# A change to a kernel

A Trainium2 kernel in Tile for eight cores. Each change is traced through the code before it is run; then its result is given, and at the end why.

## The inputs

From the reference program:

~~~python
kernel_name = 'mk_adj_preln_d2_adj_r2_7979e3'
~~~

The reference program's inputs, by name, type and shape, before any split over the cores:

~~~text
x: bfloat16 [16, 512, 384]
adj: bfloat16 [16, 512, 512]
L0_gnn_W_left: bfloat16 [2, 384, 384]
L0_gnn_W_right: bfloat16 [2, 384, 384]
L0_gnn_W_lin: bfloat16 [2, 384, 384]
L0_gnn_b_lin: bfloat16 [2, 384]
L0_gnn_ln_a: bfloat16 [2, 384]
L0_gnn_ln_b: bfloat16 [2, 384]
L1_gnn_W_left: bfloat16 [384, 384]
L1_gnn_b_left: bfloat16 [384]
L1_gnn_W_self: bfloat16 [384, 384]
L1_gnn_b_self: bfloat16 [384]
L1_gnn_W_right: bfloat16 [384, 384]
L1_gnn_b_right: bfloat16 [384]
L1_gnn_gamma: bfloat16 [384]
L1_gnn_beta: bfloat16 [384]
~~~

## The kernel

This version passes the check below.

~~~python
import contextlib
import concourse.bass as bass
import concourse.tile as tile
from concourse import mybir
from concourse.libnrt import PhysicalAddress, get_dma_mask_from_physical, logical_to_physical_core_id
F32 = mybir.dt.float32
BF16 = mybir.dt.bfloat16
U16 = mybir.dt.uint16
U32 = mybir.dt.uint32
ALU = mybir.AluOpType
ACT = mybir.ActivationFunctionType
AX = mybir.AxisListType
ET = mybir.EngineType
P = 128
S = 512
H = 384
NB = 2
IB = S // P
WARM = 13
START = ([[0], [1], [2], [3]], [[0, 1], [2, 3]])
HB = H // P
SCALE = 1.0 / float(H) ** 0.5
CORES = ("core_a", "core_b", "hbm")
def input_shard_spec():
    return {"x": (CORES, None, None), "adj": (CORES, None, None)}
ENGINES = ("pe", "act", "dve", "pool", "link", "store")
LAT_FROM = {"pe": 200, "act": 160, "dve": 150, "pool": 110, "link": 0, "store": 0, "dma": 0, None: 0}
class V:
    def __init__(self, pool, shape, dt, name, tag=None, bufs=None):
        self.args = (pool, shape, dt, name, tag, bufs)
        self.tag = tag
        self.t = None
        self.left = 0
        self.live = False
    def __call__(self):
        if self.t is None:
            pool, shape, dt, name, tag, bufs = self.args
            kw = {} if tag is None else {"tag": tag}
            if bufs is not None:
                kw["bufs"] = bufs
            self.t = pool.tile(shape, dt, name=name, **kw)
        return self.t
    def __getitem__(self, idx):
        return self()[idx]
class Op:
    __slots__ = ("seq", "alts", "deps", "users", "bonus", "vs", "eng", "start", "end", "rank", "nleft", "skip", "fn", "name", "grp")
class Sched:
    def __init__(self, caps):
        self.ops = []
        self.writer = {}
        self.readers = {}
        self.caps = caps
        self.bonus = 0
        self.grp = None
    def add(self, name, alts, r=(), w=(), at=None, skip=None):
        op = Op()
        op.seq, op.alts, op.name, op.skip = len(self.ops), alts, name, skip
        op.bonus, op.eng, op.start, op.grp = self.bonus, None, None, self.grp
        op.end = at
        deps, vs = {}, {}
        for k in r:
            if k in self.writer:
                deps[self.writer[k].seq] = self.writer[k]
        for k in w:
            if k in self.writer:
                deps[self.writer[k].seq] = self.writer[k]
            for q in self.readers.get(k, ()):
                deps[q.seq] = q
        for k in r:
            self.readers.setdefault(k, []).append(op)
        for k in w:
            self.writer[k] = op
            self.readers[k] = []
        for k in list(r) + list(w):
            v = k[0] if isinstance(k, tuple) else k
            if isinstance(v, V) and v.tag is not None:
                vs[id(v)] = v
        op.deps = [d for q, d in deps.items() if q != op.seq]
        op.vs = list(vs.values())
        op.users = []
        for d in op.deps:
            d.users.append(op)
        self.ops.append(op)
        return op
    def run(self, noise=lambda op: 0.0):
        ops = self.ops
        for op in ops:
            if op.alts:
                op.eng = op.start = op.end = None
            for v in op.vs:
                v.left, v.live = 0, False
        for op in ops:
            for v in op.vs:
                v.left += 1
        for op in reversed(ops):
            dur = op.alts[0][1] if op.alts else 0
            lat = LAT_FROM[op.alts[0][0]] if op.alts else 0
            op.rank = dur + max((u.rank - u.bonus + lat for u in op.users), default=0) + op.bonus
            op.nleft = len(op.deps)
        for op in ops:
            op.rank += noise(op)
        free = {e: 0.0 for e in ENGINES}
        live = {}
        frees = []
        pool = []
        order = []
        done = 0
        def ready_at(op, eng):
            t = 0.0
            for d in op.deps:
                lat = LAT_FROM[d.eng]
                if d.eng == eng:
                    lat = {"pe": 0, "act": 90, "dve": 125, "pool": 60}.get(eng, 0)
                t = max(t, d.end + lat)
            return t
        def finish(op):
            nonlocal done
            stack = [op]
            while stack:
                o = stack.pop()
                done += 1
                for v in o.vs:
                    v.left -= 1
                    if v.left == 0 and v.live:
                        frees.append((o.end, v.tag))
                for u in o.users:
                    u.nleft -= 1
                    if u.nleft == 0:
                        if u.skip is not None and u.skip():
                            u.end = max(d.end for d in u.deps)
                            u.eng = u.deps[0].eng
                            stack.append(u)
                        else:
                            pool.append((u, {a[0]: ready_at(u, a[0]) for a in u.alts}))
        for op in ops:
            if not op.alts:
                op.eng = "dma"
        for op in ops:
            if not op.alts:
                finish(op)
            elif not op.deps:
                pool.append((op, {a[0]: 0.0 for a in op.alts}))
        running = []
        t = 0.0
        total = len(ops)
        while done < total:
            for op in [o for o in running if o.end <= t]:
                running.remove(op)
                finish(op)
            for f in [f for f in frees if f[0] <= t]:
                frees.remove(f)
                live[f[1]] -= 1
            progress = True
            while progress:
                progress = False
                for e in ENGINES:
                    if free[e] > t:
                        continue
                    best = None
                    for op, ra in pool:
                        if e not in ra or ra[e] > t or (best is not None and op.rank <= best.rank):
                            continue
                        need = {}
                        for v in op.vs:
                            if not v.live:
                                need[v.tag] = need.get(v.tag, 0) + 1
                        if any(live.get(g, 0) + n > self.caps[g] for g, n in need.items()):
                            continue
                        if len(op.alts) > 1:
                            mine = t + next(a[1] for a in op.alts if a[0] == e)
                            worse = False
                            for a in op.alts:
                                if a[0] != e:
                                    back = sum(min(x[1] for x in o.alts if x[0] == a[0]) for o, rb in pool
                                               if a[0] in rb and rb[a[0]] <= t and o.rank > op.rank)
                                    if max(free[a[0]], t, ra[a[0]]) + back + a[1] < mine:
                                        worse = True
                            if worse:
                                continue
                        best = op
                    if best is None:
                        continue
                    alt = next(a for a in best.alts if a[0] == e)
                    dur = alt[1]
                    if e == "pe":
                        dur *= 0.82 if t < 10000 else 1.0
                    best.eng, best.start, best.end, best.fn = e, t, t + dur, alt[2]
                    free[e] = best.end
                    for v in best.vs:
                        if not v.live:
                            v.live = True
                            live[v.tag] = live.get(v.tag, 0) + 1
                    pool[:] = [x for x in pool if x[0] is not best]
                    running.append(best)
                    order.append(best)
                    progress = True
            nxt = [o.end for o in running] + [f[0] for f in frees] + [x for _, ra in pool for x in ra.values()] + list(free.values())
            nxt = [x for x in nxt if x > t]
            if not nxt:
                if done >= total:
                    break
                raise RuntimeError("schedule stuck at " + ", ".join(o.name for o, _ in pool))
            t = min(nxt)
        order.sort(key=lambda o: (o.start, o.seq))
        return order
KIND = {'T': -4502, 'bna': 49, 'd': 320, 'dT': 4518, 'hrelu': 3186, 'load': 2549, 'max': 1984, 'pmc': -6366, 'pp': 1143, 'rc': -1840, 'sel': 291, 'sq': 4135, 'u': -633, 'udev': 1664, 've': -9797, 'xadd': -2724, 'z': 2141, 'zs': 1578}
STAGE = {(0, 1): 12470, (1, 1): 2629, (2, 0): -10149, (2, 1): -6441}
def pe_ns(*cols):
    return sum(c / 1.95 + 2.0 for c in cols)
def kernel(tc, ins, outs):
    nc = tc.nc
    out = outs[0]
    with contextlib.ExitStack() as st:
        cst = st.enter_context(tc.tile_pool(name="cst", bufs=1))
        wk = st.enter_context(tc.tile_pool(name="wk", bufs=2))
        sm = st.enter_context(tc.tile_pool(name="sm", bufs=8))
        ps = st.enter_context(tc.tile_pool(name="ps", bufs=8, space=bass.MemoryType.PSUM))
        NP = NB * IB
        land = [cst.tile([P, 7, H], BF16, name=f"land{k}") for k in range(NP)]
        cc = st.enter_context(tc.collective(replica_groups=[list(range(8))], shared_outs=[t[:] for t in land], sems=NP + 1))
        caps = {"bank": 8, "hT": 4, "hv0": 2, "hv1": 2, "hv2": 2, "ud": 2, "t": 4, "e": 4, "a": 8, "z": 6, "t1": 3, "t2": 3,
                "T3": 8, "hb": 3, "junk": 2}
        sch = Sched(caps)
        add = sch.add
        def W(shape, name, tag, dt=BF16):
            return V(wk, shape, dt, name, tag, caps[tag])
        def bank(shape, dt, name):
            return V(ps, shape, dt, name, "bank")
        def small(n, name):
            return V(sm, [P, n], F32, name, None, 12)
        ones = cst.tile([P, P], BF16, name="ones")
        nc.vector.memset(ones[:], 1.0)
        mhalf = cst.tile([P, 2], F32, name="mhalf")
        nc.vector.memset(mhalf[:], -0.5)
        half = cst.tile([P, 1], F32, name="half")
        nc.vector.memset(half[:], 0.5)
        one1 = cst.tile([P, 1], BF16, name="one1")
        nc.vector.memset(one1[:], 1.0)
        ab = cst.tile([P, P], BF16, name="ab")
        nc.gpsimd.memset(ab[:], 0.0)
        warm = cst.tile([P, S], BF16, name="warm")
        nc.vector.memset(warm[:], 0.0)
        wps = ps.tile([P, S], F32, name="wps", tag="bank")
        for _ in range(WARM):
            nc.tensor.matmul(wps[:], lhsT=warm[:, 0:P], rhs=warm[:], start=True, stop=True)
        clock = [1.3]
        def arrive(key, nbytes):
            clock[0] += nbytes / 330e3
            add("load", [], w=[key], at=(clock[0] + 0.95) * 1e3)
        def load(t, src, key, nbytes):
            nc.sync.dma_start(out=t, in_=src)
            arrive(key, nbytes)
        def load_x(b):
            t = cst.tile([P, IB, H], BF16, name=f"x{b}")
            for hf in range(2):
                load(t[:, 2 * hf:2 * hf + 2, :], ins["x"][b, 2 * hf * P:(2 * hf + 2) * P].rearrange("(i p) h -> p i h", p=P), ("x", b, hf), 196608)
            return t
        def load_adj(b):
            t = cst.tile([P, IB, S], BF16, name=f"adj{b}")
            load(t[:], ins["adj"][b].rearrange("(i p) j -> p i j", p=P), ("adj", b), 524288)
            return t
        def load_w(ap, name):
            t = cst.tile([P, HB, H], BF16, name=name)
            load(t[:], ap.rearrange("(o p) h -> p o h", p=P), name, 294912)
            return t
        def load_row(ap, name):
            t = cst.tile([P, H], BF16, name=name)
            load(t[:], ap.unsqueeze(0).broadcast_to([P, H]), name, 98304)
            return t
        xs = [None] * NB
        adj = [None] * NB
        Wl, Wr, Wn = [None] * 2, [None] * 2, [None] * 2
        blin = [None] * 2
        xs[0] = load_x(0)
        adj[0] = load_adj(0)
        Wr[0] = load_w(ins["L0_gnn_W_right"][0], "wr0")
        Wl[0] = load_w(ins["L0_gnn_W_left"][0], "wl0")
        xs[1] = load_x(1)
        Wn[0] = load_w(ins["L0_gnn_W_lin"][0], "wn0")
        blin[0] = load_row(ins["L0_gnn_b_lin"][0], "blin0")
        nc.sync.dma_start(out=ab[0:HB, :], in_=ins["L0_gnn_ln_a"][0].rearrange("(k p) -> k p", p=P))
        nc.sync.dma_start(out=ab[HB:2 * HB, :], in_=ins["L0_gnn_ln_b"][0].rearrange("(k p) -> k p", p=P))
        arrive("ab", 16384)
        adj[1] = load_adj(1)
        Wr[1] = load_w(ins["L0_gnn_W_right"][1], "wr1")
        Wl[1] = load_w(ins["L0_gnn_W_left"][1], "wl1")
        Wn[1] = load_w(ins["L0_gnn_W_lin"][1], "wn1")
        blin[1] = load_row(ins["L0_gnn_b_lin"][1], "blin1")
        b1 = load_row(ins["L0_gnn_ln_b"][1], "b1")
        a1 = load_row(ins["L0_gnn_ln_a"][1], "a1")
        Wv = [load_w(ins[f"L1_gnn_W_{n}"], f"wv{q}") for q, n in enumerate(("left", "self", "right"))]
        bv = [load_row(ins[f"L1_gnn_b_{n}"][:], f"bv{q}") for q, n in enumerate(("left", "self", "right"))]
        gam = load_row(ins["L1_gnn_gamma"][:], "gam")
        bet = load_row(ins["L1_gnn_beta"][:], "bet")
        m3 = cst.tile([P, 3, P], BF16, name="m3")
        nc.gpsimd.affine_select(out=m3[:, 1, :], in_=ones[:], pattern=[[-1, P]], compare_op=ALU.is_equal, fill=0.0, base=0, channel_multiplier=1)
        nc.gpsimd.affine_select(out=m3[:, 2, :], in_=ones[:], pattern=[[1, P]], compare_op=ALU.is_gt, fill=0.0, base=0, channel_multiplier=-1)
        nc.gpsimd.affine_select(out=m3[:, 0, :], in_=ones[:], pattern=[[-1, P]], compare_op=ALU.is_gt, fill=0.0, base=0, channel_multiplier=1)
        ident = m3[:, 1, :]
        mlt = m3[:, 2, :]
        mlt32 = cst.tile([P, P], U32, name="mlt32")
        nc.vector.tensor_copy(out=mlt32[:], in_=mlt)
        xb = [cst.tile([P, IB, H], BF16, name=f"xb{b}") for b in range(NB)]
        x1b = [cst.tile([P, IB, H], BF16, name=f"x1b{b}") for b in range(NB)]
        adjT = [cst.tile([P, IB, S], BF16, name=f"adjT{b}") for b in range(NB)]
        Pm = [cst.tile([P, IB, S], BF16, name=f"pm{b}") for b in range(NB)]
        WnT = [cst.tile([P, HB, H], BF16, name=f"wnT{l}") for l in range(2)]
        WvT = [cst.tile([P, HB, H], BF16, name=f"wvT{n}") for n in range(3)]
        lnc = cst.tile([P, 2 * HB], F32, name="lnc")
        nb1 = cst.tile([P, H], BF16, name="nb1")
        nbet = cst.tile([P, H], BF16, name="nbet")
        def pe(name, cols, fn, r, w):
            add(name, [("pe", pe_ns(*cols), fn)], r, w)
        def tt(name, o, a, b, op, r, w, n=H, pool=True):
            def f(eng):
                return lambda: eng.tensor_tensor(out=o(), in0=a(), in1=b(), op=op)
            alts = [("dve", 67 + n / 1.92, f(nc.vector))]
            if pool:
                alts.append(("pool", 100 + 2 * n, f(nc.gpsimd)))
            add(name, alts, r, w)
        def copy_evac(name, o, a, n, r, w, dve2x=False):
            add(name, [("act", 53 + n / 1.2, lambda: nc.scalar.copy(out=o(), in_=a())),
                       ("dve", 68 + n / (1.92 if dve2x else 0.96), lambda: nc.vector.tensor_copy(out=o(), in_=a()))], r, w)
        def ln_block_stats(src, key, i, mv, q):
            s6 = small(6, "s6")
            add("bn", [("dve", 470, lambda: nc.vector.bn_stats(out=s6[:], in_=src[:, i, :]))], [key], [s6])
            add("bna", [("dve", 76, lambda: nc.vector.bn_aggr(out=mv()[:, 2 * q:2 * q + 2], in_=s6[:]))], [s6], [(mv, q)])
        def ln_norm(src, keys, idx):
            n = len(idx)
            mv = small(2 * n, "mv")
            for q, i in enumerate(idx):
                ln_block_stats(src, keys[q], i, mv, q)
            ve, r = small(n, "ve"), small(n, "r")
            add("ve", [("dve", 70, lambda: nc.vector.tensor_scalar(out=ve[:], in0=mv()[:].rearrange("p (q t) -> p q t", t=2)[:, :, 1], scalar1=1e-5, scalar2=None, op0=ALU.add))],
                [(mv, q) for q in range(n)], [ve])
            add("pow", [("pool", 350 + 157 * n, lambda: nc.gpsimd.tensor_tensor(out=r[:], in0=ve[:], in1=mhalf[:, 0:n], op=ALU.pow))], [ve], [r])
            zz = []
            for q, i in enumerate(idx):
                z = W([P, H], "z", "z")
                add("z", [("dve", 290, lambda z=z, q=q, i=i: nc.vector.tensor_scalar(out=z[:], in0=src[:, i, :], scalar1=mv()[:, 2 * q:2 * q + 1], scalar2=r[:, q:q + 1], op0=ALU.subtract, op1=ALU.mult))],
                    [keys[q], (mv, q), r], [z])
                zz.append(z)
            return zz
        def flip(zz, hT, idx, affine):
            n = len(idx)
            tr = bank([P, HB, n * P], BF16, "tr")
            def f():
                for q in range(n):
                    for k in range(HB):
                        nc.tensor.transpose(out=tr[:, k, q * P:(q + 1) * P], in_=zz[q][:, k * P:(k + 1) * P], identity=ident)
            pe("flip", [P] * (HB * n), f, zz, [tr])
            cs = slice(idx[0] * P, (idx[-1] + 1) * P)
            if affine:
                for k in range(HB):
                    add("hrelu", [("act", 55 + 186 + n * P / 1.2, lambda k=k: nc.scalar.activation(out=hT[:, k, cs], in_=tr[:, k, :], func=ACT.Relu, scale=lnc[:, k:k + 1], bias=lnc[:, HB + k:HB + k + 1]))],
                        [tr, "lnc"], [(hT, k, i) for i in idx])
            else:
                add("hrelu", [("dve", 68 + n * H / 1.92, lambda: nc.vector.tensor_scalar(out=hT[:, :, cs], in0=tr[:], scalar1=0.0, scalar2=None, op0=ALU.max)),
                              ("act", 53 + n * H / 1.2, lambda: nc.scalar.activation(out=hT[:, :, cs], in_=tr[:], func=ACT.Relu))],
                    [tr], [(hT, k, i) for i in idx for k in range(HB)])
        def hkeys(hT, idx=range(IB)):
            return [(hT, k, i) for i in idx for k in range(HB)]
        def centred_wT(w, wkey, t, tkey):
            mp = bank([P, HB], F32, "mp")
            def f():
                for k in range(HB):
                    for o in range(HB):
                        nc.tensor.matmul(mp[:, k:k + 1], lhsT=w[:, o, k * P:(k + 1) * P], rhs=one1[:], start=(o == 0), stop=(o == HB - 1))
            pe("mp", [30] * 9, f, [wkey], [mp])
            mn = small(HB, "mn")
            add("mn", [("dve", 68, lambda: nc.vector.tensor_scalar(out=mn[:], in0=mp[:], scalar1=-1.0 / H, scalar2=None, op0=ALU.mult))], [mp], [mn])
            for k in range(HB):
                p = bank([P, H], BF16, "wtr")
                def f2(k=k, p=p):
                    for o in range(HB):
                        nc.tensor.transpose(out=p[:, o * P:(o + 1) * P], in_=w[:, o, k * P:(k + 1) * P], identity=ident)
                pe("wtr", [P] * HB, f2, [wkey], [p])
                add("wev", [("dve", 325, lambda k=k, p=p: nc.vector.tensor_scalar(out=t[:, k, :], in0=p[:], scalar1=mn[:, k:k + 1], scalar2=None, op0=ALU.add)),
                            ("act", 464, lambda k=k, p=p: nc.scalar.activation(out=t[:, k, :], in_=p[:], func=ACT.Identity, bias=mn[:, k:k + 1]))],
                    [p, mn], [(tkey, k)])
        def centred_row(row, key, name):
            t = row
            junk = W([P, H], "junk", "junk")
            sb = small(1, "sb")
            add("rsum", [("act", 510, lambda: nc.scalar.activation(out=junk[:], in_=row[:], func=ACT.Identity, scale=-1.0 / H, accum_out=sb[:]))], [key], [junk, sb])
            add("rcen", [("dve", 229, lambda: nc.vector.tensor_scalar(out=t[:], in0=row[:], scalar1=sb[:], scalar2=None, op0=ALU.add))], [sb], [key, name])
            return t
        def negated(row, key, t, name):
            add("neg", [("pool", 1132, lambda: nc.gpsimd.tensor_scalar(out=t[:], in0=row[:], scalar1=-1.0, scalar2=None, op0=ALU.mult))], [key], [name])
        def prep_adj(b):
            aT, pm = adjT[b], Pm[b]
            for j in range(IB):
                p = bank([P, S], BF16, "atr")
                def f(j=j, p=p):
                    for i in range(IB):
                        nc.tensor.transpose(out=p[:, i * P:(i + 1) * P], in_=adj[b][:, i, j * P:(j + 1) * P], identity=ident)
                pe("atr", [P] * IB, f, [("adj", b)], [p])
                copy_evac("aTev", lambda j=j: aT[:, j, :], lambda p=p: p[:], S, [p], [("adjT", b, j)], dve2x=True)
                def cp(o, a, n, r, w):
                    add("pmc", [("pool", 90 + n / 1.4, lambda: nc.gpsimd.tensor_copy(out=o(), in_=a())),
                                ("dve", 65 + n / 3.84, lambda: nc.vector.tensor_copy(out=o(), in_=a())),
                                ("act", 93 + n / 1.2, lambda: nc.scalar.copy(out=o(), in_=a()))], r, w)
                cp(lambda j=j: pm[:, j, 0:(j + 1) * P], lambda j=j: aT[:, j, 0:(j + 1) * P], (j + 1) * P, [("adjT", b, j)], [("pm", b, j, 0)])
                if j < IB - 1:
                    cp(lambda j=j: pm[:, j, (j + 1) * P:], lambda j=j: adj[b][:, j, (j + 1) * P:], (IB - 1 - j) * P, [("adj", b)], [("pm", b, j, 1)])
                add("pmd", [("dve", 202, lambda j=j: nc.vector.copy_predicated(out=pm[:, j, j * P:(j + 1) * P], mask=mlt.bitcast(U16), data=adj[b][:, j, j * P:(j + 1) * P]))],
                    [("adj", b)], [("pm", b, j, 0)])
        def sumsq(c):
            junk = W([P, H], "junk", "junk")
            ss = small(1, "ss")
            add("sq", [("act", 464, lambda: nc.scalar.activation(out=junk[:], in_=c[:, 0:H], func=ACT.Square, accum_out=ss[:]))], [c], [junk, ss])
            return ss
        def scaled(c, r):
            z = W([P, H], "z", "z")
            add("zs", [("act", 464, lambda: nc.scalar.activation(out=z[:], in_=c[:, 0:H], func=ACT.Identity, scale=r[:])),
                       ("dve", 525, lambda: nc.vector.tensor_scalar(out=z[:], in0=c[:, 0:H], scalar1=r[:], scalar2=None, op0=ALU.mult))], [c, r], [z])
            return z
        def affine_relu_add(z, a, akey, nb, nbkey, xpb, xkey):
            t1, t2 = W([P, H], "t1", "t1"), W([P, H], "t2", "t2")
            tt("t1", lambda: t1[:], lambda: z[:], lambda: a[:], ALU.mult, [z, akey], [t1])
            tt("t2", lambda: t2[:], lambda: t1[:], lambda: nb[:], ALU.max, [t1, nbkey], [t2], pool=False)
            tt("xadd", lambda: xpb, lambda: t2[:], lambda: xpb, ALU.add, [t2, xkey], [xkey])
        def proj_row(h, wT, wkey, brow, bkey, t, j):
            p = bank([P, H], F32, "hvp")
            def f():
                for k in range(HB):
                    nc.tensor.matmul(p[:], lhsT=h[:, k, j * P:(j + 1) * P], rhs=wT[:, k, :], start=(k == 0), stop=(k == HB - 1))
            pe("hvp", [H] * HB, f, hkeys(h, [j]) + [(wkey, k) for k in range(HB)] + [(t, "one")], [p])
            hb = W([P, H], "hb", "hb")
            o1 = add("hvev", [("dve", 470, lambda: nc.vector.tensor_tensor(out=t[:, j, 0:H], in0=p[:], in1=brow[:], op=ALU.add)),
                              ("act", 372, lambda: nc.scalar.copy(out=hb[:], in_=p[:]))], [p, bkey], [hb, (t, j)])
            add("hvadd", [("pool", 865, lambda: nc.gpsimd.tensor_tensor(out=t[:, j, 0:H], in0=hb[:], in1=brow[:], op=ALU.add))], [hb, bkey], [(t, j)],
                skip=lambda: o1.eng == "dve")
        def ones_col(t, h):
            add("one", [("pool", 40, lambda: nc.gpsimd.memset(t[:, :, H:H + 1], 1.0))], hkeys(h), [(t, "one")])
        def l0_layer(l, b, h):
            hl = W([P, IB, H + 1], "hl", "hv0")
            ones_col(hl, h)
            pj = []
            for w, wkey, nm in ((Wr[l], f"wr{l}", "hv2"), (Wl[l], f"wl{l}", "hv1")):
                t = W([P, HB, S], nm, nm)
                for k in range(HB):
                    p = bank([P, S], F32, "pp")
                    def f(w=w, k=k, p=p):
                        for o in range(HB):
                            nc.tensor.matmul(p[:], lhsT=w[:, o, k * P:(k + 1) * P], rhs=h[:, o, :], start=(o == 0), stop=(o == HB - 1))
                    pe("pp", [S] * HB, f, hkeys(h) + [wkey, (t, "slot")], [p])
                    copy_evac("ppev", lambda t=t, k=k: t[:, k, :], lambda p=p: p[:], S, [p], [(t, k)])
                pj.append(t)
            pR, pL = pj
            udp = bank([P, IB, P], F32, "udp")
            def fd():
                for j in range(IB):
                    js = slice(j * P, (j + 1) * P)
                    for k in range(HB):
                        nc.tensor.matmul(udp[:, j, :], lhsT=h[:, k, js], rhs=pR[:, k, js], start=(k == 0), stop=(k == HB - 1))
            pe("udp", [P] * (IB * HB), fd, hkeys(h) + [(pR, k) for k in range(HB)], [udp])
            ud = W([P, IB, P], "ud", "ud", F32)
            copy_evac("udev", lambda: ud[:], lambda: udp[:], S, [udp], [ud])
            at = []
            for j in range(IB):
                js = slice(j * P, (j + 1) * P)
                u = bank([P, S], F32, "u")
                def f(j=j, js=js, u=u):
                    for k in range(HB):
                        nc.tensor.matmul(u[:, 0:(j + 1) * P], lhsT=h[:, k, js], rhs=pL[:, k, 0:(j + 1) * P], start=(k == 0), stop=(k == HB - 1))
                    if j < IB - 1:
                        for k in range(HB):
                            nc.tensor.matmul(u[:, (j + 1) * P:], lhsT=h[:, k, js], rhs=pR[:, k, (j + 1) * P:], start=(k == 0), stop=(k == HB - 1))
                pe("u", [S] * HB, f, hkeys(h) + [(q, k) for k in range(HB) for q in (pL, pR)], [u])
                add("sel", [("dve", 202, lambda u=u, js=js, j=j: nc.vector.copy_predicated(out=u[:, js], mask=mlt32[:], data=ud[:, j, :]))], [ud], [u])
                t = W([P, S], "t", "t", F32)
                add("t", [("dve", 602, lambda t=t, u=u, j=j: nc.vector.tensor_tensor(out=t[:], in0=u[:], in1=Pm[b][:, j, :], op=ALU.mult))],
                    [u, ("pm", b, j, 0), ("pm", b, j, 1)], [t])
                e = W([P, S], "e", "e")
                add("exp", [("act", 520, lambda t=t, e=e: nc.scalar.activation(out=e[:], in_=t[:], func=ACT.Exp, scale=SCALE))], [t], [e])
                a = W([P, S], "a", "a")
                tt("a", lambda a=a: a[:], lambda e=e: e[:], lambda j=j: adjT[b][:, j, :], ALU.mult, [e, ("adjT", b, j)], [a], n=S)
                at.append(a)
            for j in range(IB):
                proj_row(h, WnT[l], ("wnT", l), blinc[l], f"blinc{l}", hl, j)
            hn = W([P, HB, S], "hn", "hT")
            zz = []
            for i in range(IB):
                c = bank([P, H + 1], F32, "c")
                def f(i=i, c=c):
                    for j in range(IB):
                        nc.tensor.matmul(c[:], lhsT=at[j][:, i * P:(i + 1) * P], rhs=hl[:, j, :], start=(j == 0), stop=(j == IB - 1))
                pe("c", [H + 1] * IB, f, at + [(hl, j) for j in range(IB)] + [(hl, "one")], [c])
                ss = sumsq(c)
                es, sd, dn, r = small(1, "es"), small(1, "sd"), small(1, "dn"), small(1, "r")
                add("es", [("dve", 66, lambda c=c, es=es: nc.vector.tensor_scalar(out=es[:], in0=c[:, H:H + 1], scalar1=1e-10, scalar2=1e-3, op0=ALU.add, op1=ALU.mult))], [c], [es])
                add("pow", [("pool", 505, lambda ss=ss, sd=sd: nc.gpsimd.tensor_tensor(out=sd[:], in0=ss[:], in1=half[:], op=ALU.pow))], [ss], [sd])
                add("dn", [("dve", 70, lambda dn=dn, sd=sd, es=es: nc.vector.scalar_tensor_tensor(out=dn[:], in0=sd[:], scalar=(H - 1.0) ** -0.5, in1=es[:], op0=ALU.mult, op1=ALU.add))], [sd, es], [dn])
                add("rc", [("dve", 75, lambda r=r, dn=dn: nc.vector.reciprocal(out=r[:], in_=dn[:]))], [dn], [r])
                z = scaled(c, r)
                if l == 0:
                    zz.append(z)
                else:
                    affine_relu_add(z, a1, "a1", nb1, "nb1", xb[b][:, i, :], ("xb", b, i))
                if i % 2 == 1:
                    idx = [i - 1, i]
                    if l == 1:
                        zz = ln_norm(xb[b], [("xb", b, q) for q in idx], idx)
                    flip(zz, hn, idx, l == 0)
                    zz = []
            if l == 1:
                for i in range(IB):
                    tt("x1b", lambda i=i: x1b[b][:, i, :], lambda i=i: xb[b][:, i, :], lambda: bet[:], ALU.add, [("xb", b, i), "bet"], [("x1b", b, i)])
            return hn
        def l1_layer(b, h):
            Ts, T3s, Zs = [], [], []
            for i in range(IB):
                isl = slice(i * P, (i + 1) * P)
                u = bank([P, S], F32, "u")
                def f(u=u, isl=isl):
                    for k in range(HB):
                        nc.tensor.matmul(u[:], lhsT=h[:, k, isl], rhs=h[:, k, :], start=(k == 0), stop=(k == HB - 1))
                pe("u1", [S] * HB, f, hkeys(h), [u])
                m, nm, Z = small(1, "m"), small(1, "nm"), small(1, "Z")
                add("max", [("dve", 600, lambda u=u, m=m: nc.vector.reduce_max(out=m[:], in_=u[:], axis=AX.X))], [u], [m])
                add("nm", [("dve", 70, lambda m=m, nm=nm: nc.vector.tensor_scalar(out=nm[:], in0=m[:], scalar1=-SCALE, scalar2=None, op0=ALU.mult))], [m], [nm])
                e = W([P, S], "e", "e")
                add("exp1", [("act", 664, lambda u=u, nm=nm, e=e, Z=Z: nc.scalar.activation(out=e[:], in_=u[:], func=ACT.Exp, scale=SCALE, bias=nm[:], accum_out=Z[:]))], [u, nm], [e, Z])
                d = W([P, S], "d", "t")
                tt("d", lambda d=d: d[:], lambda e=e: e[:], lambda i=i: adj[b][:, i, :], ALU.mult, [e], [d], n=S)
                dT = bank([P, S], BF16, "dT")
                def f2(d=d, dT=dT):
                    for j in range(IB):
                        nc.tensor.transpose(out=dT[:, j * P:(j + 1) * P], in_=d[:, j * P:(j + 1) * P], identity=ident)
                pe("dT", [P] * IB, f2, [d], [dT])
                T, T3 = W([P, S], "T", "a"), W([P, 3, P], "T3", "T3")
                copy_evac("T", lambda T=T: T[:], lambda dT=dT: dT[:], S, [dT], [T], dve2x=True)
                tt("T3", lambda T3=T3: T3[:], lambda T=T, isl=isl: T[:, isl].unsqueeze(1).broadcast_to([P, 3, P]), lambda: m3[:], ALU.mult, [T], [T3])
                Ts.append(T)
                T3s.append(T3)
                Zs.append(Z)
            hv = []
            for n in range(3):
                t = W([P, IB, H + 1], f"hv{n}", f"hv{n}")
                ones_col(t, h)
                for j in range(IB):
                    proj_row(h, WvT[n], ("wvT", n), bvc[n], f"bvc{n}", t, j)
                hv.append(t)
            for i in range(IB):
                T, T3, Z = Ts[i], T3s[i], Zs[i]
                c = bank([P, H + 1], F32, "c")
                def f(i=i, T=T, T3=T3, c=c):
                    mm = [(T[:, j * P:(j + 1) * P], hv[0 if j > i else 2][:, j, :]) for j in range(IB) if j != i]
                    mm += [(T3[:, n, :], hv[n][:, i, :]) for n in range(3)]
                    for q, (lt, rh) in enumerate(mm):
                        nc.tensor.matmul(c[:], lhsT=lt, rhs=rh, start=(q == 0), stop=(q == len(mm) - 1))
                pe("c1", [H + 1] * 6, f, [T, T3] + [(hv[0 if j > i else 2], j) for j in range(IB) if j != i] + [(hv[n], i) for n in range(3)] + [(hv[n], "one") for n in range(3)], [c])
                ss = sumsq(c)
                sp, q2, ve, r = small(1, "sp"), small(1, "q2"), small(1, "ve"), small(1, "r")
                add("sp", [("dve", 70, lambda sp=sp, Z=Z, c=c: nc.vector.scalar_tensor_tensor(out=sp[:], in0=Z[:], scalar=1e-10, in1=c[:, H:H + 1], op0=ALU.mult, op1=ALU.add))], [Z, c], [sp])
                add("q2", [("dve", 70, lambda sp=sp, q2=q2: nc.vector.scalar_tensor_tensor(out=q2[:], in0=sp[:], scalar=1e-12, in1=sp[:], op0=ALU.mult, op1=ALU.mult))], [sp], [q2])
                add("ve", [("dve", 70, lambda ve=ve, ss=ss, q2=q2: nc.vector.scalar_tensor_tensor(out=ve[:], in0=ss[:], scalar=1.0 / H, in1=q2[:], op0=ALU.mult, op1=ALU.add))], [ss, q2], [ve])
                add("pow", [("pool", 505, lambda r=r, ve=ve: nc.gpsimd.tensor_tensor(out=r[:], in0=ve[:], in1=mhalf[:, 0:1], op=ALU.pow))], [ve], [r])
                z = scaled(c, r)
                affine_relu_add(z, gam, "gam", nbet, "nbet", x1b[b][:, i, :], ("x1b", b, i))
                o = add("send", [("pool", 700, lambda k=b * IB + i: send(k))], [("x1b", b, i)], [("sent", b, i)])
                o.name = ("send", b * IB + i)
                k = b * IB + i
                add("link", [("link", 1900, None)], [("sent", b, i)], [("landed", k)])
                add("fly", [("store", 2300, None)], [("landed", k), ("stored", k - 1)], [("stored", k)])
        first, last = [True], [None]
        def send(k):
            src = x1b[k // IB][:, k % IB, :]
            for arm in tc.SwitchCoreId([ET.Pool, ET.SP], n=256):
                me = arm.logical % 8
                base = arm.logical - me
                ph0 = logical_to_physical_core_id(base, arm.node_id_4)
                pa0 = PhysicalAddress.from_phys(ph0, node_id=arm.node_id_4)
                if me != 0:
                    mask = get_dma_mask_from_physical(int(arm) % 128, ph0)
                    cc.remote_dma(land[k][:, me - 1, :], src, remote_sem=cc.sems[k], local_sem=cc.sems[NP], pid=pa0.pnc, routing_id=pa0.rid, dma_engine_mask=mask)
                    if k == last[0]:
                        cc.wait_inc(cc.sems[NP], bin(mask).count("1") * NP, acquire_for_writing=[t[:] for t in x1b], block_collective=True)
                else:
                    if first[0]:
                        cc.wait_entry_barrier(synchronizes=[])
                    b, i = divmod(k, IB)
                    nc.sync.dma_start(out=out[b, i * P:(i + 1) * P, :], in_=src)
                    arrivals = sum(bin(get_dma_mask_from_physical(logical_to_physical_core_id(base + q, arm.node_id_4), ph0)).count("1") for q in range(1, 8))
                    cc.wait_inc(cc.sems[k], arrivals, acquire=[land[k][:]])
                    nc.sync.dma_start(
                        out=out.rearrange("(r b) (i p) h -> b i p r h", b=NB, p=P)[b, i, :, 1:, :],
                        in_=land[k][:])
            first[0] = False
        BONUS = 8000
        hT = [W([P, HB, S], f"h0{b}", "hT") for b in range(NB)]
        blinc, bvc = [None] * 2, [None] * 3
        for b in range(NB):
            sch.bonus = BONUS * (1 - b)
            for idx in START[b]:
                flip(ln_norm(xs[b], [("x", b, i // 2) for i in idx], idx), hT[b], idx, False)
            prep_adj(b)
        sch.bonus = 0
        centred_wT(Wn[0], "wn0", WnT[0], ("wnT", 0))
        blinc[0] = centred_row(blin[0], "blin0", "blinc0")
        lnp = bank([P, P], BF16, "lnp")
        pe("lnp", [P], lambda: nc.tensor.transpose(out=lnp[:], in_=ab[:], identity=ident), ["ab"], [lnp])
        add("lnc", [("dve", 70, lambda: nc.vector.tensor_copy(out=lnc[:], in_=lnp[:, 0:2 * HB]))], [lnp], ["lnc"])
        centred_wT(Wn[1], "wn1", WnT[1], ("wnT", 1))
        blinc[1] = centred_row(blin[1], "blin1", "blinc1")
        negated(b1, "b1", nb1, "nb1")
        negated(bet, "bet", nbet, "nbet")
        for b in range(NB):
            for i in range(IB):
                tt("xb", lambda b=b, i=i: xb[b][:, i, :], lambda b=b, i=i: xs[b][:, i, :], lambda: b1[:], ALU.add, [("x", b, i // 2), "b1"], [("xb", b, i)])
        for n in range(3):
            centred_wT(Wv[n], f"wv{n}", WvT[n], ("wvT", n))
            bvc[n] = centred_row(bv[n], f"bv{n}", f"bvc{n}")
        for l in range(2):
            for b in range(NB):
                sch.bonus = BONUS * (1 - b)
                sch.grp = (l, b)
                hT[b] = l0_layer(l, b, hT[b])
        for b in range(NB):
            sch.bonus = BONUS * (1 - b)
            sch.grp = (2, b)
            l1_layer(b, hT[b])
        order = sch.run(lambda op: KIND.get(op.name if isinstance(op.name, str) else op.name[0], 0) + STAGE.get(op.grp, 0))
        last[0] = [o.name[1] for o in order if o.name[0] == "send"][-1]
        busy = {e: sum(o.end - o.start for o in order if o.eng == e) for e in ENGINES}
        print("planned", max(o.end for o in order), {e: round(v) for e, v in busy.items()})
        with tc.manual_schedule(engines={ET.PE, ET.Activation, ET.DVE, ET.Pool}):
            for o in order:
                if o.fn is not None:
                    o.fn()
~~~

## The check

Each version is built for the chip and then run in the instruction-level simulator with its race detector on. The run must end, and the outputs must be finite and agree with the reference within bounds. A version can fail by a data race, a semaphore race, a deadlock, NaN or inf, wrong values, a read of memory that it has not written, or a refusal by the build. The simulator fills memory that was never written with NaN and refuses most reads of bytes that still belong to an earlier tile. Tile gives a tile its slot at its first write; tiles of one tag take their slots in the order in which the code first writes them, while other ready work may be reordered; a deadlock over slots is found when the kernel is built.

## Change 1, to the kernel above

~~~diff
--- before.py
+++ after.py
@@ -19,10 +19,19 @@
 WARM = 13
 START = ([[0], [1], [2], [3]], [[0, 1], [2, 3]])
 HB = H // P
+NW = 5
+SH = H // 8
 SCALE = 1.0 / float(H) ** 0.5
 CORES = ("core_a", "core_b", "hbm")
 def input_shard_spec():
-    return {"x": (CORES, None, None), "adj": (CORES, None, None)}
+    return {
+        "x": (CORES, None, None),
+        "adj": (CORES, None, None),
+        "L0_gnn_W_lin": (None, CORES, None),
+        "L1_gnn_W_left": (CORES, None),
+        "L1_gnn_W_self": (CORES, None),
+        "L1_gnn_W_right": (CORES, None),
+    }
 ENGINES = ("pe", "act", "dve", "pool", "link", "store")
 LAT_FROM = {"pe": 200, "act": 160, "dve": 150, "pool": 110, "link": 0, "store": 0, "dma": 0, None: 0}
 class V:
@@ -203,8 +212,8 @@
             t = min(nxt)
         order.sort(key=lambda o: (o.start, o.seq))
         return order
-KIND = {'T': -4502, 'bna': 49, 'd': 320, 'dT': 4518, 'hrelu': 3186, 'load': 2549, 'max': 1984, 'pmc': -6366, 'pp': 1143, 'rc': -1840, 'sel': 291, 'sq': 4135, 'u': -633, 'udev': 1664, 've': -9797, 'xadd': -2724, 'z': 2141, 'zs': 1578}
-STAGE = {(0, 1): 12470, (1, 1): 2629, (2, 0): -10149, (2, 1): -6441}
+KIND = {'max': 4243, 'lnc': 6102, 'z': 471, 'rc': -1653, 'fly': -1170, 'link': -7139, 'rcen': 839, 'arrive': 3225, 'rsum': -2527, 'zs': 1914, 'pmc': 424, 'xadd': -1002, 'sp': 3, 'udev': 1787, 'x1b': 7047, 'exp': -3591, 'dT': -208, 'atr': -1379, 'hvp': -1115, 't1': 3299, 'sq': -3292, 'c1': -740, 'lnp': 624, 'q2': 463, 'T': 153, 'pow': 1696, 'exp1': -219, 'one': -1680, 'bna': 1545, 'dn': -1239, 'hrelu': -878, 'flip': 928, 'mn': -2123, 'tot': 4263, 'aTev': 553}
+STAGE = {(0, 0): 19930, (1, 1): 771, (2, 0): -10976, (0, 1): 9653, (2, 1): -24989}
 def pe_ns(*cols):
     return sum(c / 1.95 + 2.0 for c in cols)
 def kernel(tc, ins, outs):
@@ -217,7 +226,10 @@
         ps = st.enter_context(tc.tile_pool(name="ps", bufs=8, space=bass.MemoryType.PSUM))
         NP = NB * IB
         land = [cst.tile([P, 7, H], BF16, name=f"land{k}") for k in range(NP)]
-        cc = st.enter_context(tc.collective(replica_groups=[list(range(8))], shared_outs=[t[:] for t in land], sems=NP + 1))
+        NS = NW * HB
+        share = cst.tile([P, NS * SH // 2 + NS], F32, name="share")
+        shares = cst.tile([P, 8, NS * SH // 2 + NS], F32, name="shares")
+        cc = st.enter_context(tc.collective(replica_groups=[list(range(8))], shared_outs=[t[:] for t in land] + [shares[:]], sems=NP + 2))
         caps = {"bank": 8, "hT": 4, "hv0": 2, "hv1": 2, "hv2": 2, "ud": 2, "t": 4, "e": 4, "a": 8, "z": 6, "t1": 3, "t2": 3,
                 "T3": 8, "hb": 3, "junk": 2}
         sch = Sched(caps)
@@ -234,8 +246,8 @@
         nc.vector.memset(mhalf[:], -0.5)
         half = cst.tile([P, 1], F32, name="half")
         nc.vector.memset(half[:], 0.5)
-        one1 = cst.tile([P, 1], BF16, name="one1")
-        nc.vector.memset(one1[:], 1.0)
+        wsh = cst.tile([P, NW, H], BF16, name="wsh")
+        nc.gpsimd.memset(wsh[:], 0.0)
         ab = cst.tile([P, P], BF16, name="ab")
         nc.gpsimd.memset(ab[:], 0.0)
         warm = cst.tile([P, S], BF16, name="warm")
@@ -269,14 +281,16 @@
             return t
         xs = [None] * NB
         adj = [None] * NB
-        Wl, Wr, Wn = [None] * 2, [None] * 2, [None] * 2
+        Wl, Wr = [None] * 2, [None] * 2
         blin = [None] * 2
         xs[0] = load_x(0)
+        load(wsh[0:SH, 0:2, :], ins["L0_gnn_W_lin"].rearrange("l p h -> p l h"), ("wsh", 0), 73728)
+        for q, n in enumerate(("left", "self", "right")):
+            load(wsh[0:SH, 2 + q, :], ins[f"L1_gnn_W_{n}"][:, :], ("wsh", 1 + q), 36864)
         adj[0] = load_adj(0)
         Wr[0] = load_w(ins["L0_gnn_W_right"][0], "wr0")
         Wl[0] = load_w(ins["L0_gnn_W_left"][0], "wl0")
         xs[1] = load_x(1)
-        Wn[0] = load_w(ins["L0_gnn_W_lin"][0], "wn0")
         blin[0] = load_row(ins["L0_gnn_b_lin"][0], "blin0")
         nc.sync.dma_start(out=ab[0:HB, :], in_=ins["L0_gnn_ln_a"][0].rearrange("(k p) -> k p", p=P))
         nc.sync.dma_start(out=ab[HB:2 * HB, :], in_=ins["L0_gnn_ln_b"][0].rearrange("(k p) -> k p", p=P))
@@ -284,11 +298,9 @@
         adj[1] = load_adj(1)
         Wr[1] = load_w(ins["L0_gnn_W_right"][1], "wr1")
         Wl[1] = load_w(ins["L0_gnn_W_left"][1], "wl1")
-        Wn[1] = load_w(ins["L0_gnn_W_lin"][1], "wn1")
         blin[1] = load_row(ins["L0_gnn_b_lin"][1], "blin1")
         b1 = load_row(ins["L0_gnn_ln_b"][1], "b1")
         a1 = load_row(ins["L0_gnn_ln_a"][1], "a1")
-        Wv = [load_w(ins[f"L1_gnn_W_{n}"], f"wv{q}") for q, n in enumerate(("left", "self", "right"))]
         bv = [load_row(ins[f"L1_gnn_b_{n}"][:], f"bv{q}") for q, n in enumerate(("left", "self", "right"))]
         gam = load_row(ins["L1_gnn_gamma"][:], "gam")
         bet = load_row(ins["L1_gnn_beta"][:], "bet")
@@ -298,9 +310,12 @@
         nc.gpsimd.affine_select(out=m3[:, 0, :], in_=ones[:], pattern=[[-1, P]], compare_op=ALU.is_gt, fill=0.0, base=0, channel_multiplier=1)
         ident = m3[:, 1, :]
         mlt = m3[:, 2, :]
+        idsum = cst.tile([P, SH + 1], BF16, name="idsum")
+        nc.vector.tensor_copy(out=idsum[:, 0:SH], in_=m3[:, 1, 0:SH])
+        nc.vector.memset(idsum[:, SH:SH + 1], 1.0)
         mlt32 = cst.tile([P, P], U32, name="mlt32")
         nc.vector.tensor_copy(out=mlt32[:], in_=mlt)
-        xb = [cst.tile([P, IB, H], BF16, name=f"xb{b}") for b in range(NB)]
+        xb = xs
         x1b = [cst.tile([P, IB, H], BF16, name=f"x1b{b}") for b in range(NB)]
         adjT = [cst.tile([P, IB, S], BF16, name=f"adjT{b}") for b in range(NB)]
         Pm = [cst.tile([P, IB, S], BF16, name=f"pm{b}") for b in range(NB)]
@@ -360,24 +375,37 @@
                     [tr], [(hT, k, i) for i in idx for k in range(HB)])
         def hkeys(hT, idx=range(IB)):
             return [(hT, k, i) for i in idx for k in range(HB)]
-        def centred_wT(w, wkey, t, tkey):
-            mp = bank([P, HB], F32, "mp")
-            def f():
-                for k in range(HB):
-                    for o in range(HB):
-                        nc.tensor.matmul(mp[:, k:k + 1], lhsT=w[:, o, k * P:(k + 1) * P], rhs=one1[:], start=(o == 0), stop=(o == HB - 1))
-            pe("mp", [30] * 9, f, [wkey], [mp])
-            mn = small(HB, "mn")
-            add("mn", [("dve", 68, lambda: nc.vector.tensor_scalar(out=mn[:], in0=mp[:], scalar1=-1.0 / H, scalar2=None, op0=ALU.mult))], [mp], [mn])
+        def turn_shares():
+            sums = share[:, NS * SH // 2:]
+            for q0, q1 in ((0, 8), (8, NS)):
+                p = bank([P, q1 - q0, SH + 1], F32, "shp")
+                def f(q0=q0, q1=q1, p=p):
+                    for q in range(q0, q1):
+                        n, k = divmod(q, HB)
+                        nc.tensor.matmul(p[:, q - q0, :], lhsT=wsh[:, n, k * P:(k + 1) * P], rhs=idsum[:], start=True, stop=True)
+                pe("shp", [64] * (q1 - q0), f, [("wsh", q) for q in range(4)], [p])
+                copy_evac("shev", lambda q0=q0, q1=q1: share[:, q0 * SH // 2:q1 * SH // 2].bitcast(BF16).rearrange("p (q e) -> p q e", e=SH), lambda p=p: p[:, :, 0:SH], (q1 - q0) * SH, [p], [("share", q0)])
+                add("shs", [("dve", 75, lambda q0=q0, q1=q1, p=p: nc.vector.tensor_copy(out=sums[:, q0:q1], in_=p[:, :, SH]))], [p], [("share", q0, 1)])
+            def send_round():
+                inc = cc.remote_dma_broadcast_einops(shares[:], share[:], remote_sem=cc.sems[NP + 1], repeat="R p f -> S p R f")
+                cc.wait_inc(cc.sems[NP + 1], inc, acquire=[shares[:]])
+            add("round", [("pool", 150, send_round)], [("share", 0), ("share", 8), ("share", 0, 1), ("share", 8, 1)], ["sharing"])
+            add("arrive", [("link", 9000, None)], ["sharing"], ["shares"])
+            tot, mn = small(NS, "tot"), small(NS, "mn")
+            add("tot", [("dve", 200, lambda: nc.vector.reduce_sum(out=tot[:], in_=shares[:, :, NS * SH // 2:].rearrange("p r q -> p q r"), axis=AX.X))], ["shares"], [tot])
+            add("mn", [("dve", 68, lambda: nc.vector.tensor_scalar(out=mn[:], in0=tot[:], scalar1=-1.0 / H, scalar2=None, op0=ALU.mult))], [tot], [mn])
+            return mn
+        def centred_wT(n, mn, t, tkey):
             for k in range(HB):
-                p = bank([P, H], BF16, "wtr")
-                def f2(k=k, p=p):
-                    for o in range(HB):
-                        nc.tensor.transpose(out=p[:, o * P:(o + 1) * P], in_=w[:, o, k * P:(k + 1) * P], identity=ident)
-                pe("wtr", [P] * HB, f2, [wkey], [p])
-                add("wev", [("dve", 325, lambda k=k, p=p: nc.vector.tensor_scalar(out=t[:, k, :], in0=p[:], scalar1=mn[:, k:k + 1], scalar2=None, op0=ALU.add)),
-                            ("act", 464, lambda k=k, p=p: nc.scalar.activation(out=t[:, k, :], in_=p[:], func=ACT.Identity, bias=mn[:, k:k + 1]))],
-                    [p, mn], [(tkey, k)])
+                q = n * HB + k
+                def o(k=k):
+                    return t[:, k, :].rearrange("p (r e) -> p r e", e=SH)
+                def i(q=q):
+                    return shares[:, :, q * SH // 2:(q + 1) * SH // 2].bitcast(BF16)
+                add("wev", [("dve", 235, lambda o=o, i=i, q=q: nc.vector.tensor_scalar(out=o(), in0=i(), scalar1=mn[:, q:q + 1], scalar2=None, op0=ALU.add)),
+                            ("act", 510, lambda o=o, i=i, q=q: nc.scalar.activation(out=o(), in_=i(), func=ACT.Identity, bias=mn[:, q:q + 1])),
+                            ("pool", 1140, lambda o=o, i=i, q=q: nc.gpsimd.tensor_scalar(out=o(), in0=i(), scalar1=mn[:, q:q + 1], scalar2=None, op0=ALU.add))],
+                    ["shares", mn], [(tkey, k)])
         def centred_row(row, key, name):
             t = row
             junk = W([P, H], "junk", "junk")
@@ -564,7 +592,7 @@
                 k = b * IB + i
                 add("link", [("link", 1900, None)], [("sent", b, i)], [("landed", k)])
                 add("fly", [("store", 2300, None)], [("landed", k), ("stored", k - 1)], [("stored", k)])
-        first, last = [True], [None]
+        last = [None]
         def send(k):
             src = x1b[k // IB][:, k % IB, :]
             for arm in tc.SwitchCoreId([ET.Pool, ET.SP], n=256):
@@ -578,8 +606,6 @@
                     if k == last[0]:
                         cc.wait_inc(cc.sems[NP], bin(mask).count("1") * NP, acquire_for_writing=[t[:] for t in x1b], block_collective=True)
                 else:
-                    if first[0]:
-                        cc.wait_entry_barrier(synchronizes=[])
                     b, i = divmod(k, IB)
                     nc.sync.dma_start(out=out[b, i * P:(i + 1) * P, :], in_=src)
                     arrivals = sum(bin(get_dma_mask_from_physical(logical_to_physical_core_id(base + q, arm.node_id_4), ph0)).count("1") for q in range(1, 8))
@@ -587,7 +613,6 @@
                     nc.sync.dma_start(
                         out=out.rearrange("(r b) (i p) h -> b i p r h", b=NB, p=P)[b, i, :, 1:, :],
                         in_=land[k][:])
-            first[0] = False
         BONUS = 8000
         hT = [W([P, HB, S], f"h0{b}", "hT") for b in range(NB)]
         blinc, bvc = [None] * 2, [None] * 3
@@ -597,20 +622,21 @@
                 flip(ln_norm(xs[b], [("x", b, i // 2) for i in idx], idx), hT[b], idx, False)
             prep_adj(b)
         sch.bonus = 0
-        centred_wT(Wn[0], "wn0", WnT[0], ("wnT", 0))
+        wmean = turn_shares()
+        centred_wT(0, wmean, WnT[0], ("wnT", 0))
         blinc[0] = centred_row(blin[0], "blin0", "blinc0")
         lnp = bank([P, P], BF16, "lnp")
         pe("lnp", [P], lambda: nc.tensor.transpose(out=lnp[:], in_=ab[:], identity=ident), ["ab"], [lnp])
         add("lnc", [("dve", 70, lambda: nc.vector.tensor_copy(out=lnc[:], in_=lnp[:, 0:2 * HB]))], [lnp], ["lnc"])
-        centred_wT(Wn[1], "wn1", WnT[1], ("wnT", 1))
+        centred_wT(1, wmean, WnT[1], ("wnT", 1))
         blinc[1] = centred_row(blin[1], "blin1", "blinc1")
         negated(b1, "b1", nb1, "nb1")
         negated(bet, "bet", nbet, "nbet")
         for b in range(NB):
             for i in range(IB):
-                tt("xb", lambda b=b, i=i: xb[b][:, i, :], lambda b=b, i=i: xs[b][:, i, :], lambda: b1[:], ALU.add, [("x", b, i // 2), "b1"], [("xb", b, i)])
+                tt("xb", lambda b=b, i=i: xb[b][:, i, :], lambda b=b, i=i: xs[b][:, i, :], lambda: b1[:], ALU.add, ["b1"], [("xb", b, i), ("x", b, i // 2)])
         for n in range(3):
-            centred_wT(Wv[n], f"wv{n}", WvT[n], ("wvT", n))
+            centred_wT(2 + n, wmean, WvT[n], ("wvT", n))
             bvc[n] = centred_row(bv[n], f"bv{n}", f"bvc{n}")
         for l in range(2):
             for b in range(NB):
~~~

### Trace

1. The hunks in order.
- `NW = 5`, `SH = 48`; the spec shards five weights over eight cores.
- KIND and STAGE: new priorities.
- `share` [128, 375] F32, `shares` [128, 8, 375] F32 and a tenth semaphore, `sems[9]`.
- `one1` goes; `wsh` [128, 5, 384] BF16 comes, zeroed on Pool.
- Loads of `Wn` and `Wv` go; four loads into `wsh[0:48]` come.
- `idsum` [128, 49]; `xb = xs`.
- `turn_shares` (tag "bank", `tot`, `mn`) and a rewritten `centred_wT`.
- `wait_entry_barrier` and `first` go.
- The `xb` add writes in place with new keys; the calls pass `wmean`.

2. Priorities. `order` is a list in simulated start order, and an op enters `pool` only when `nleft == 0`, so any rank gives a dependency-respecting emission. Could the new ranks exhaust the eight banks, with eight `u` tiles held before `udp` gets one? The planner would raise "schedule stuck". `need` against `caps` keeps a started plan within its slots, but whether this plan sticks cannot be computed by hand here. This remains a small risk. The new ops take two `shp` banks, whose evacuations depend only on those matmuls, and the fifteen `wtr` and five `mp` banks vanish, so bank pressure falls.

3. Shapes of the shards. `L0_gnn_W_lin` becomes [2, 48, 384]; "l p h -> p l h" gives [48, 2, 384], matching `wsh[0:SH, 0:2, :]`. The L1 weights become [48, 384], matching `wsh[0:SH, 2 + q, :]`. Rows 48 to 127 are written by `nc.gpsimd.memset(wsh[:], 0.0)`, traced before the loads, so Tile orders the overlap. The contraction over 128 rows reads no unwritten byte.

4. The turn. For q=0: n=0, k=0, `lhsT=wsh[:, 0, 0:128]`, `rhs=idsum` [128, 49]. The output is [128, 49]: columns 0 to 47 are W[e, h] turned, and column 48 is the row sum from `idsum[:, SH:SH + 1]` = 1. q=7 gives n=2, k=1; q=14 gives n=4, k=2. Bank bytes: 8·49·4 = 1568 and 7·49·4 = 1372, both under 2048. Each matmul has `start=True`; does this erase its neighbours in the bank? The Trainium skill's PSUM page states that the first flag clears the written-bits, not the data, and no group here accumulates over several matmuls. The data survive.

5. Evacuation. For q0=0 the target is `share[:, 0:192]`, that is 384 bf16 as [8, 48]; for q0=8 it is 192:360, that is 336 bf16 as [7, 48]. Sums go to 360 + q: 360:368 and 368:375. All 375 words are written before `round`, whose reads name all four keys. The bf16 and fp32 writers touch disjoint words. ScalarE and VectorE may both read one `shp` bank; as with `c`, Tile serializes two engines on one bank of a tile, so this is no bank conflict.

6. The exchange. `remote_dma_broadcast_einops(shares[:], share[:], remote_sem=cc.sems[NP + 1], ...)` sends 375 words to a slot per rank, and `cc.wait_inc(cc.sems[NP + 1], inc, acquire=[shares[:]])` follows. Index 9 is within `sems=NP + 2` = 10, and neither the eight landing semaphores nor `sems[8]` share it, so one round meets one wait. Could later traffic fill the count? `send` names only `cc.sems[k]` with k from 0 to 7, and `cc.sems[NP]`. The helper's body, and whether its own rank is included in `inc`, are not printed; the eight-slot destination with dimension R fits that reading.

7. Does blocking Pool in that wait hang? The producers of `share` are PE, ACT, DVE and Pool ops emitted earlier, and SP loads; none needs a later Pool op, since the order is topological. All eight cores execute the round outside any core-id arm, so each peer's send exists. No wait cycle forms.

8. The removed barrier. Earlier rank 0 sent nothing, so it alone called `wait_entry_barrier`. Now rank 0 sends in the round like the others, and its first output work follows that round. The other seven never called the barrier explicitly before their `remote_dma`. How the collective handles ready signals inside a remote send is not printed; the deletion is consistent with the send doing it. `share` is never rewritten, so an unawaited local completion exposes no overwrite.

9. Values. `tot` adds `shares[:, :, 360:375]` over r; `mn = -tot/384`. `wev` for q=4 reads words 96:120, i.e. 48 bf16 per rank, into `t[:, 1, :]` viewed as [8, 48], so e-global = 48r + e. The old code gave the same layout: transposed blocks `o*P + p`, mean over rows. Slot order must equal shard order; the output path also treats rank r as shard r. `mn` now has 15 columns, and `mn[:, q:q+1]` is an F32 per-partition scalar. The Pool alternative reads and writes only SBUF.

10. Does `xb = xs` spoil the layer norm? `bn` and `z` read `("x", b, i // 2)`; the add now writes that key along with `("xb", b, i)`. For i=0 the readers from `ln_norm`, added earlier, become dependencies; i=1 then depends on i=0's write, and i=3 on i=2's. Later readers of the original x do not exist. In-place input and output coincide exactly, so nothing is skewed.

11. Space, with 32-byte padding. cst: land 43008, share 1504, shares 12000, wsh 3840, ones/ab/warm 1536, mhalf/half 64, x 6144, adj 8192, Wl/Wr 9216, nine rows 6912, m3 768, idsum 128, mlt32 512, x1b 6144, adjT 8192, Pm 8192, WnT 4608, WvT 6912, lnc 32, negated rows 1536: 129440. wk: 74688. sm: fourteen names of 384 plus two of 768: 6912. Total 211040, against about 212992 (208 KiB). It fits by roughly 1.9 KB, provided the collective takes no more than that.

12. Stale names: `one1`, `Wn`, `Wv` and `first` have no remaining use in the printed code. `last` is still set.

13. No fault was followed to a failure. The riskiest new access is the read of `shares` by `tot` and `wev`; `cc.wait_inc(cc.sems[NP + 1], inc, acquire=[shares[:]])` closes it. Residual risk lies in the unseen broadcast helper, the narrow space and the planner's slots. The forecast is a pass.

Verdict before the run: it passes the check (chance of passing: 80 in 100).

### Result

The version passed the check.

## Why change 1 passed

A near version produced NaN or inf:

~~~text
concourse.bass_interp.WorkerFailure: Worker process crashed during simulation: 3 (exit code 1), 6 (exit code 1), 7 (exit code 1)
Worker 3 raised bass_rust.NonfiniteError: share_114 has 1 nonfinite elements, 0.0010416666666666667%
(The other workers' errors are in this exception's `raised`, and on stderr.)
~~~

From that version to this one (the hunks that bear on the fault; 2 others are left out):

~~~diff
--- before.py
+++ after.py
@@ -228,6 +228,6 @@
         land = [cst.tile([P, 7, H], BF16, name=f"land{k}") for k in range(NP)]
         NS = NW * HB
-        share = cst.tile([P, NS * SH + 2 * NS], BF16, name="share")
-        shares = cst.tile([P, 8, NS * SH + 2 * NS], BF16, name="shares")
+        share = cst.tile([P, NS * SH // 2 + NS], F32, name="share")
+        shares = cst.tile([P, 8, NS * SH // 2 + NS], F32, name="shares")
         cc = st.enter_context(tc.collective(replica_groups=[list(range(8))], shared_outs=[t[:] for t in land] + [shares[:]], sems=NP + 2))
         caps = {"bank": 8, "hT": 4, "hv0": 2, "hv1": 2, "hv2": 2, "ud": 2, "t": 4, "e": 4, "a": 8, "z": 6, "t1": 3, "t2": 3,
@@ -377,5 +377,5 @@
             return [(hT, k, i) for i in idx for k in range(HB)]
         def turn_shares():
-            sums = share[:, NS * SH:].bitcast(F32)
+            sums = share[:, NS * SH // 2:]
             for q0, q1 in ((0, 8), (8, NS)):
                 p = bank([P, q1 - q0, SH + 1], F32, "shp")
@@ -385,5 +385,5 @@
                         nc.tensor.matmul(p[:, q - q0, :], lhsT=wsh[:, n, k * P:(k + 1) * P], rhs=idsum[:], start=True, stop=True)
                 pe("shp", [64] * (q1 - q0), f, [("wsh", q) for q in range(4)], [p])
-                copy_evac("shev", lambda q0=q0, q1=q1: share[:, q0 * SH:q1 * SH].rearrange("p (q e) -> p q e", e=SH), lambda p=p: p[:, :, 0:SH], (q1 - q0) * SH, [p], [("share", q0)])
+                copy_evac("shev", lambda q0=q0, q1=q1: share[:, q0 * SH // 2:q1 * SH // 2].bitcast(BF16).rearrange("p (q e) -> p q e", e=SH), lambda p=p: p[:, :, 0:SH], (q1 - q0) * SH, [p], [("share", q0)])
                 add("shs", [("dve", 75, lambda q0=q0, q1=q1, p=p: nc.vector.tensor_copy(out=sums[:, q0:q1], in_=p[:, :, SH]))], [p], [("share", q0, 1)])
             def send_round():
~~~

The place where it could most easily have broken is `share`, which packs two formats into one tile: bf16 weight slices and fp32 row sums. The line that keeps it right is `share = cst.tile([P, NS * SH // 2 + NS], F32, name="share")`.

The near version declared `NS * SH + 2 * NS` = 750 BF16 columns and wrote the sums through `share[:, NS * SH:].bitcast(F32)`. The message counts one nonfinite element as 0.0010416666666666667%. One in 96000 gives that figure, and 128 · 750 = 96000, so the check counted `share` as bf16 elements. The version that passed holds the same bytes, and a nonfinite weight or sum would have spoiled its result too, so the element is the low half of an fp32 sum. The bits of that half are mantissa, and they make a bf16 inf or NaN when bits 14 to 7 are all ones. That depends on data, which fits workers 3, 6 and 7 being listed.

In F32 each sum is one element. Each word of the weight part is a pair of bf16 values, and its exponent comes from the upper one, so finite weights give a finite word. The bf16 view is kept only for the weights, by `.bitcast(BF16)`.

The rule comes from the message and the stated finiteness check. The bytes are the same in both versions. That the chip would accept the near version is not run.

The trace in hindsight. Steps 5 and 9 traced the layout rightly (375 words, the bf16 view of words 96:120), but no step asked how a finiteness check reads a tile of mixed formats, so the near version's risk stayed unexamined.

Step 7 is false in "blocking Pool in that wait": this `cc.wait_inc`, without `block_collective=True`, only declares that the semaphore will gain a count, so this call executes nothing and holds no engine; this core's later accesses of `shares` wait.

Step 11's total recounts to 211040, leaving about 1,800 bytes. Steps 6 and 8 rested on the unprinted broadcast and ready signalling, and step 2 left the planner open. The pass settles, for the check, that the build fits, the plan does not stick and the removed `wait_entry_barrier` is not missed.

To carry over. When a change packs two formats into one tile, check every element for finiteness in the dtype of each view through which an instruction or a DMA reads it: an fp32 value read through a BF16 view can show an inf or NaN in its low half, while pairs of finite bf16 values read through an F32 view stay finite.
